# A change to a kernel

A Trainium2 kernel in raw Bass. Each change is traced through the code before it is run; then its result is given, and at the end why.

## The inputs

From the reference program:

~~~python
kernel_name = 'mk_gnn_preln_d2_gnn_r8_e4c010'
~~~

The reference program's inputs, by name, type and shape:

~~~text
x: float32 [2500, 256]
src: int32 [40000]
dst: int32 [40000]
edge_attr_128: float32 [40000, 128]
edge_attr_64: float32 [40000, 64]
L0_gnn_W1: float32 [256, 256]
L0_gnn_att_src1: float32 [4, 64]
L0_gnn_att_dst1: float32 [4, 64]
L0_gnn_b1: float32 [256]
L0_gnn_W2: float32 [256, 256]
L0_gnn_att_src2: float32 [1, 256]
L0_gnn_att_dst2: float32 [1, 256]
L0_gnn_b2: float32 [256]
L1_gnn_W_node: float32 [256, 128]
L1_gnn_b_node: float32 [128]
L1_gnn_W_edge: float32 [128, 128]
L1_gnn_b_edge: float32 [128]
L1_gnn_W_dist: float32 [64, 128]
L1_gnn_b_dist: float32 [128]
L1_gnn_W_comb: float32 [256, 256]
~~~

## The kernel

This version passes the check below. Parts that the changes do not touch are left out, as marked.

~~~python
from contextlib import ExitStack
import concourse.bass as bass
from concourse import mybir
FP32 = mybir.dt.float32
BF16 = mybir.dt.bfloat16
FP8 = mybir.dt.float8e4
U8 = mybir.dt.uint8
I32 = mybir.dt.int32
ALU = mybir.AluOpType
ACT = mybir.ActivationFunctionType
AX_X = mybir.AxisListType.X
P = 128
N, E = 2500, 40000
D = 256
HID = 128
DE, DC = 128, 64
# ... lines 17 to 27 left out
HALF = 64
HALVES = 2 * EC // HALF
# ... lines 30 to 36 left out
TURN = 8
TURNS = STEPS // TURN
# ... lines 39 to 42 left out
RING = BATCHES * TURN
# ... lines 44 to 55 left out
GROUP = 4
PAIR = 2
PER_ITER = 2 * GROUP
assert PER_ITER == TURN
FIRST_PART = 160
ATTRS = 2 * 2 * GROUP * 128
FIRST_GATHERS = 6
NOW_A, NOW_B = 40, 31
NB = 25
NA = N // NB
HOT = NB + NA
DIV_SHIFT = 16
DIV_MUL = -(-(1 << DIV_SHIFT) // NB)
SHARE = 20
# ... lines 70 to 75 left out
def bcast(ap, dims):
    return bass.AP(tensor=ap.tensor, offset=ap.offset, ap=[ap.ap[0], *dims])
# ... lines 78 to 82 left out
    def link(ins):
        count[0] += 1
        ins.then_inc(sem, 1)
        eng.wait_ge(sem, count[0])
# ... lines 87 to 91 left out
    def take(self, rows, shape, dt=FP32):
        n = 1
        for d in shape:
            n *= d
        words = -(-n * (1 if dt in (U8, FP8) else 2 if dt == BF16 else 4) // 4)
        assert self.at + words <= self.size, (self.at, words, self.size)
        ap = self.flat[0:rows, self.at:self.at + words]
        self.at += words
        if dt != FP32:
            ap = ap.bitcast(dt)[:, 0:n]
        if len(shape) > 1:
            names = [f"d{i}" for i in range(len(shape))]
            ap = ap.rearrange(f"p ({' '.join(names)}) -> p {' '.join(names)}", **dict(zip(names[1:], shape[1:])))
        return ap
# ... lines 106 to 109 left out
    def sb(self, name, shape, dt=FP32, ctx=None):
        return (ctx or self.ctx).enter_context(self.nc.sbuf_tensor(name, shape, dt))
    def ps(self, name, shape, dt=FP32, ctx=None):
        return (ctx or self.ctx).enter_context(self.nc.psum_tensor(name, shape, dt))
    def sem(self, name):
        self.sems.append(self.nc.alloc_semaphore(name=name))
        return self.sems[-1]
    def free_sems(self):
        self.nc.clear_and_free_semaphores(self.sems)
        self.nc.all_engine_barrier()
        self.sems = []
    def dram(self, name, shape, dt=FP32):
        return self.nc.dram_tensor(name, shape, dt).ap()
def keep_for_all(k):
    k.x = k.sb("x_nodes", [P, NT, D])
    k.nodes = k.sb("nodes", [P, NT, D + 12])
    k.ident = k.sb("ident", [P, P])
    k.mirror = k.sb("mirror", [P, P])
    k.iota_n = k.sb("iota_n", [P, P])
    k.no_node = k.sb("no_node", [P, 1])
    k.hot = k.sb("hot", [P, EP], U8)
    k.hot_key = k.sb("hot_key", [P, 1])
    k.minus_key = k.sb("minus_key", [P, 1])
    k.same = k.sb("same", [ER, EC + 1])
    k.stop = k.sb("stop", [ER, EC + 1])
    k.open = k.sb("open", [ER, 2, EC])
    k.row_stop = k.sb("row_stop", [4, 2, ER])
    k.row_first = k.sb("row_first", [ER, 1], I32)
    k.step_tile_p = k.sb("step_tile_p", [VP, VC], I32)
    k.slot = k.sb("slot", [1, STEPS // LIST, LOAD], I32)
    k.need = k.sb("need", [1, STEPS // LIST, LOAD], I32)
    k.msg_slot = k.sb("msg_slot", [1, STEPS // LIST + 1, LOAD], I32)
    k.node_tile_before = k.sb("node_tile_before", [1, STEPS // LIST + 1, LOAD], I32)
    k.tile_src = k.sb("tile_src", [TE, ETP], I32)
    k.step_dst = k.sb("step_dst", [TE, STEPS * 2])
    k.start_at = k.sb("start_at", [P, NT], I32)
    k.w1 = k.sb("w1_ext", [P, 2, D + 12])
    k.w2 = k.sb("w2_ext", [P, 2, D + 3])
    k.wn = k.sb("w_node", [P, 2, HID])
    k.b1 = k.sb("b1_cols", [P, 2])
    k.b2 = k.sb("b2_row", [P, D])
    k.bn = k.sb("bn_row", [P, HID])
# ... lines 152 to 159 stand in the diff
    k.bank = [k.ps(f"bank{i}", [P, 512]) for i in range(8)]
class Rows:
    def __init__(self, k, name, width):
        self.width = width
        self.ring = k.ring[:, 0:2 * RING * width].rearrange("p (s c) -> p s c", c=width)
        self.pairs = k.ring[:, 0:2 * RING * width].rearrange("p (s c) -> p s c", c=2 * width)
        self.landing = [k.sem(f"{name}landing{n}") for n in range(LANDING)]
        self.landed = k.sem(name + "landed")
    def report(self, pool, t):
        pool.wait_ge(self.landing[t % LANDING], 16 * (t // LANDING + 1))
        pool.sem_inc(self.landed, 1)
    def gather(self, k, pool, table_dram, t):
        if t >= BEHIND:
            self.report(pool, t - BEHIND)
        pool.indirect_dma_start(self.ring[:, t % (2 * RING), :], None, table_dram,
                                bass.IndirectOffsetOnAxis(ap=k.tile_src[:, t:t + 1], axis=0)
                                ).then_inc(self.landing[t % LANDING], 16)
    def pair(self, slot):
        return self.pairs[:, bass.ds(slot, 1), :].rearrange("p a c -> p (a c)")
def prepare_edges(k, block, room, src, dst):
    k.dst_rows = k.dram("dst_rows", [ETP, TE], I32)
    k.src_rows = k.dram("src_rows", [ETP, TE], I32)
    k.src_ab = k.dram("src_ab", [2, EC, ER], U8)
    k.spread = {4: k.dram("spread4", [EP, 8]), 1: k.dram("spread1", [EP, 2])}
    iota_i = room.take(P, [NPAD], I32)
    iota_f = iota_i.bitcast(FP32)
    part_i = room.take(P, [1], I32)
    part_f = room.take(P, [1])
    node_i = room.take(P, [NT], I32)
    node_f = room.take(P, [NT])
    pair_i = room.take(KEY_ROWS, [KEYS // 2], I32)
    step_i = room.take(VP, [VC], I32)
    step_f = room.take(VP, [VC])
    last_i = room.take(KEY_ROWS, [KEYS], I32)
    last_f = room.take(KEY_ROWS, [KEYS])
    key_i = room.take(KEY_ROWS, [KEYS // 2], I32)
    key_f = room.take(KEY_ROWS, [KEYS // 2])
    dst_w = room.take(ER, [EC + 2], I32)
    src_i = room.take(ER, [EC], I32)
# ... lines 199 to 272 left out
        link = chain(pool, pool_chain)
# ... lines 274 to 295 left out
    def _(sp):
# ... lines 297 to 326 left out
        for i in range(4):
            for part, (first, count) in enumerate(((NB, NA), (0, NB))):
                row = k.src_ab[part].rearrange("j r -> (j r)")[i * n:(i + 1) * n]
                sp.dma_start(k.hot[first:first + count, i * n:(i + 1) * n],
                             bass.AP(tensor=row.tensor, offset=row.offset, ap=[[0, count], [1, n]])
                             ).then_inc(hot_in[i], 16)
        sp.wait_ge(zero_ready, 1)
        for width, at in ((8, k.spread[4]), (2, k.spread[1])):
            sp.dma_start(at.rearrange("(p j) c -> p (j c)", p=ER).rearrange("p (n j) -> p n j", j=EC),
                         bcast(zeros, [[0, width], [1, EC]])).then_inc(k.zero_out, 16)
        sp.dma_start(k.parts_dram[ET * P:TILES * P, 0:EC], zeros).then_inc(k.zero_out, 16)
        sp.dma_start(k.parts_dram[ET * P:TILES * P, EC:D + HID], zeros[:, 0:D + HID - EC]).then_inc(k.zero_out, 16)
# ... lines 339 to 375 left out
    def early_tables(dve):
        link = links[0]
# ... lines 378 to 380 left out
        link(dve.tensor_tensor(k.hot_key[:, :], k.hot_key[:, :], part_f, ALU.add))
# ... lines 382 to 384 left out
        link(dve.tensor_tensor(win, step_f, ps_steps[0:VP, :], ALU.subtract))
        link(dve.tensor_scalar(win, win, float(P), None, ALU.mult))
    def step_lists(dve):
        link = links[0]
        link(dve.memset(tab_f, 0.0))
        link(dve.tensor_copy(tab_f[:, 0, 0:STEPS], ps_list))
        link(dve.tensor_tensor(tab_f[:, 1, SUM_LAG:STEPS + SUM_LAG], iota_f[0:1, 0:STEPS], tab_f[:, 0, 0:STEPS],
                               ALU.subtract))
# ... lines 393 to 395 left out
        link(dve.tensor_scalar(k.need[:, :, :].rearrange("a i s -> a (i s)"), tab_f[:, 0, 0:STEPS], 2.0, 2.0, ALU.mult,
                               ALU.add))
# ... lines 398 to 400 left out
        for n, (ring, (factor, shift), to) in enumerate((
                (RING, BY_RING, k.slot[:, :, :].rearrange("a i s -> a (i s)")),
# ... lines 403 to 406 left out
            link(dve.scalar_tensor_tensor(to, whole, -float(ring), pair, ALU.mult, ALU.add))
    @block.vector
    def _(dve):
        link = chain(dve, dve_chain)
# ... lines 411 to 421 left out
        link(dve.tensor_tensor(key_f, key_i, pair_i, ALU.add))
# ... lines 423 to 429 left out
        dve.scalar_tensor_tensor(src_f[:, 1, :], src_q, -float(NB), src_i, ALU.mult, ALU.add).then_inc(ab_ready, 1)
# ... lines 431 to 446 left out
    def beside(dve, v):
        link = links[0]
# ... lines 449 to 453 left out
        elif v == 1:
            link(dve.tensor_scalar(k.stop[:, :], k.same[:, :], -1.0, -NEG, ALU.add, ALU.mult))
# ... lines 456 to 461 left out
        elif v == 4:
            link(dve.tensor_reduce(rowflag[:, 1:2], k.stop[:, 1:1 + EC], AX_X, ALU.min))
            dve.tensor_copy(rowflag4, bcast(rowflag, [[1, 2], [0, 4]])).then_inc(flag_ready, 1)
            dve.wait_ge(flag_ready, 1)
            dve.sem_inc(k.tables_ready, 1)
        elif v == 5:
# ... lines 468 to 470 left out
            dve.tensor_tensor(dst_vf, dst_v, bass.AP(tensor=win.tensor, offset=win.offset,
                                                     ap=[win.ap[0], [1, VC], [0, 2], [0, TE]]),
                              ALU.subtract).then_inc(v_ready, 1)
# ... lines 474 to 484 left out
    def compare(dve, i):
        if i % (SHARES // 2) == 0:
            dve.wait_ge(hot_in[i * 2 // SHARES], 32)
        part = k.hot[0:HOT, i * SHARE * P // 2:(i + 1) * SHARE * P // 2]
        dve.tensor_scalar(part.bitcast(FP8), part, k.hot_key[0:HOT, :], None, ALU.is_equal, saturate=False).then_inc(k.hot_ready, 1)
    def compare_scalar(act, i):
        if i == EARLY_SHARES or i % (SHARES // 4) == 0:
            act.wait_ge(hot_in[i * 4 // SHARES], 32)
        part = k.hot[0:HOT, i * SHARE * P:(i + 1) * SHARE * P]
        away = k.step_ex[0:HOT, 0:SHARE * P // 2].bitcast(BF16)
        act.wait_ge(k.key_ready, 1)
        at_least(act, k.hot_rest, i - EARLY_SHARES)
        act.activation(away, part, ACT.Abs, bias=k.minus_key[0:HOT, :]).then_inc(k.away_ready, 1)
        act.wait_ge(k.away_ready, i - EARLY_SHARES + 1)
        act.activation(part.bitcast(FP8), away, ACT.Relu, bias=1.0, scale=-1.0, saturate=False).then_inc(k.hot_rest, 1)
    def find_starts(dve):
        link = links[0]
        node_b = bcast(node_f, [[1, NT], [0, TE]])
        dve.wait_ge(rows_in, 16 * NT)
        link(dve.tensor_tensor(cmp, rows, node_b, ALU.is_lt))
        link(dve.tensor_reduce(count, cmp, AX_X, ALU.add))
        link(dve.tensor_tensor(cmp, rows, node_b, ALU.is_equal))
        link(dve.tensor_reduce(has, cmp, AX_X, ALU.max))
        link(dve.scalar_tensor_tensor(start, node_tile_f, float(TE), count, ALU.mult, ALU.add))
        link(dve.tensor_scalar(has, has, -float(SKIP), float(SKIP), ALU.mult, ALU.add))
        dve.tensor_tensor(k.start_at[:, :], start, has, ALU.add).then_inc(k.start_ready, 1)
    return rest_tensor, beside, compare_scalar, find_starts
def at_least(eng, sem, value):
    if not isinstance(value, int) or value > 0:
        eng.wait_ge(sem, value)
def rolled(eng, n, body, by=1):
    body(0)
    if by > 1:
        rounds = (n - 2) // by
        with eng.Fori(0, rounds) as r:
            for i in range(by):
                body(by * r + i + 1)
        for it in range(by * rounds + 1, n):
            body(it)
        return
    with eng.Fori(1, n - 1) as it:
        body(it)
    body(n - 1)
def rolled_ring(eng, body):
    full = ROLLED // BATCHES
    body(0, 0)
    with eng.Fori(1, BATCHES) as i:
        body(i, i)
    with eng.Fori(1, full) as o:
        with eng.Fori(0, BATCHES) as i:
            body(BATCHES * o + i, i)
    with eng.Fori(0, ROLLED - BATCHES * full) as i:
        body(BATCHES * full + i, i)
    for it in range(ROLLED, TURNS):
        body(it, it % BATCHES)
def still(v, n):
    return not isinstance(v, int) or v < n
def step_list(eng, regs, table, i, n):
    eng.load(regs, table[0:1, bass.ds(i, 1), 0:len(regs)].rearrange("a i s -> a (i s)"))
    return [eng.snap(r, min_val=0, max_val=n - 1) for r in regs]
def load_weights(k, block, room, x, w1, att_s1, att_d1, b1, w2, att_s2, att_d2, b2, w_node, b_node, w_edge, b_edge,
                 w_dist, b_dist, w_comb):
    H = att_s1.shape[0]
    C = D // H
    att = room.take(P, [4, D])
    prod = room.take(P, [2, D])
    we = room.take(DE, [HID])
# ... lines 552 to 559 stand in the diff
    loaded = k.sem("w_loaded")
    turned = k.sem("w_turned")
    turned_out = k.sem("w_turned_out")
    folded = k.sem("w_folded")
    dve_chain = k.sem("w_chain")
    k.x_in = [k.sem(f"x_in{i}") for i in range(NT // GROUP)]
    k.w1_ready = k.sem("w1_ready")
    links = []
    def everywhere(ap, n):
        return bass.AP(tensor=ap.tensor, offset=ap.offset, ap=[[0, P], [1, n]])
    @block.scalar
    def _(act):
        act.wait_ge(preset, 1)
        for c in range(2):
            act.dma_start(k.w1[:, c, 0:H * (C + 1)].rearrange("p (h n) -> p h n", h=H)[:, :, 0:C],
                          w1[c * P:(c + 1) * P, :].rearrange("p (h n) -> p h n", h=H)).then_inc(w1_in, 16)
        for n, a in enumerate((att_s1, att_d1)):
            act.dma_start(att[:, n, :], everywhere(a, D)).then_inc(w1_in, 16)
        act.wait_ge(k.last_in, 16)
        act.wait_ge(k.src_in, 16)
        for n in range(NT // GROUP):
            first, whole = GROUP * n, min(GROUP, NT - 1 - GROUP * n)
            act.dma_start(k.x[:, first:first + whole, :],
                          x[first * P:(first + whole) * P, :].rearrange("(i p) c -> p i c", p=P)
                          ).then_inc(k.x_in[n], 16)
        act.dma_start(k.x[0:NLAST, NT - 1, :], x[(NT - 1) * P:N, :]).then_inc(k.x_in[NT // GROUP - 1], 16)
    def other_weights(act):
        for n, a in enumerate((att_s2, att_d2)):
            act.dma_start(att[:, 2 + n, :], everywhere(a, D)).then_inc(loaded, 16)
        for c in range(2):
            act.dma_start(k.b1[:, c:c + 1], b1[c * P:(c + 1) * P].rearrange("(n a) -> n a", a=1)
                          ).then_inc(loaded, 16)
        act.dma_start(k.b2[:, :], everywhere(b2, D)).then_inc(loaded, 16)
        act.dma_start(k.bn[:, :], everywhere(b_node, HID)).then_inc(loaded, 16)
        act.dma_start(k.w_dist[DC:DC + 1, :], b_dist.rearrange("(a n) -> a n", a=1)).then_inc(loaded, 16)
        act.dma_start(be, b_edge.rearrange("(n a) -> n a", a=1)).then_inc(loaded, 16)
        act.dma_start(k.w2[:, :, 0:D], w2.rearrange("(c p) n -> p c n", p=P)).then_inc(loaded, 16)
        act.dma_start(k.wn[:, :, :], w_node.rearrange("(c p) n -> p c n", p=P)).then_inc(loaded, 16)
        act.dma_start(k.w_comb1[:, :], w_comb[0:HID, :]).then_inc(loaded, 16)
        act.dma_start(wc2, w_comb[HID:2 * HID, :]).then_inc(loaded, 16)
        act.dma_start(we, w_edge).then_inc(loaded, 16)
        act.dma_start(k.w_dist[0:DC, :], w_dist).then_inc(loaded, 16)
    @block.vector
    def _(dve):
        link = chain(dve, dve_chain)
        links.append(link)
# ... lines 606 to 613 stand in the diff
        for n in range(2):
            for c in range(2):
                link(dve.tensor_tensor(prod[:, c, :].rearrange("p (h n) -> p h n", h=H),
                                       k.w1[:, c, 0:H * (C + 1)].rearrange("p (h n) -> p h n", h=H)[:, :, 0:C],
                                       att[:, n, :].rearrange("p (h n) -> p h n", h=H), ALU.mult))
            link(dve.tensor_reduce(k.w1[:, :, H * (C + 1) + H * n:H * (C + 1) + H * (n + 1)],
                                   prod.rearrange("p c (h n) -> p c h n", h=H), AX_X, ALU.add))
        dve.sem_inc(k.w1_ready, 1)
    def fold_tensor(pe):
        pe.wait_ge(loaded, 16 * 14)
# ... lines 624 to 630 stand in the diff
        for n in range(2):
            link(dve.tensor_tensor(prod, k.w2[:, :, 0:D], bcast(att[:, 2 + n, :], [[0, 2], [1, D]]), ALU.mult))
            link(dve.tensor_reduce(k.w2[:, :, D + 1 + n:D + 2 + n], prod.rearrange("p c (h n) -> p c h n", h=1), AX_X,
                                   ALU.add))
        dve.wait_ge(turned, 1)
# ... lines 636 to 648 stand in the diff
    cols = w.shape[2]
    norm = sums_in < 2
    table = k.nodes[:, :, 0:cols]
    width = D + heads if heads else cols
    inv = room.take(P, [NT, max(sums_in, 1)])
    stats = room.take(P, [NT, 6])
    mv = room.take(P, [NT, 2])
    rstd = room.take(P, [NT])
    shift = room.take(P, [NT])
    eps = room.take(P, [1])
    h = room.take(P, [2, D])
    ht = room.take(P, [2, 2, P])
    ps_t = [k.bank[i][:, 0:2 * P].rearrange("p (c n) -> p c n", n=P) for i in range(2)]
    ps_o = [k.bank[2 + i][:, 0:cols] for i in range(2)]
    aggr = k.sem(name + "aggr")
    root = k.sem(name + "root")
    normed = k.sem(name + "normed")
    h_ready = k.sem(name + "h_ready")
    h_turned = k.sem(name + "h_turned")
    ht_ready = k.sem(name + "ht_ready")
    projected = k.sem(name + "projected")
    out_ready = k.sem(name + "out_ready")
    stored = k.sem(name + "stored")
    alpha_out = k.sem(name + "alpha_out")
    dve_chain = k.sem(name + "chain")
    stat_chain = k.sem(name + "stat_chain")
    scaled = k.sem(name + "scaled")
    CH = 4
    AT_ONCE = 4
    groups = NT // AT_ONCE
    links = []
    def prepare(dve, g):
        for v in range(AT_ONCE * g, AT_ONCE * (g + 1)):
            if x_ready and v % AT_ONCE == 0:
                dve.wait_ge(x_ready[g], 32 if g == groups - 1 else 16)
            if sums_in:
                dve.wait_ge(scaled, v + 1)
            dve.bn_stats(stats[:, v, :], x_in[:, v, :]).then_inc(stat_chain, 1)
            if sums_in and v + 2 < NT:
                add_sums(dve, v + 2)
# ... lines 689 to 691 left out
    def add_sums(dve, v):
        dve.scalar_tensor_tensor(x_in[:, v, :], k.nodes[:, v, 0:D], inv[:, v, :], x_in[:, v, :], ALU.mult,
                                 ALU.add).then_inc(scaled, 1)
# ... lines 695 to 702 left out
        link = chain(dve, dve_chain)
# ... lines 704 to 718 left out
    def _(act):
        def deviation(g):
            few = slice(AT_ONCE * g, AT_ONCE * (g + 1))
            act.wait_ge(aggr, AT_ONCE * (g + 1) + 1)
            act.activation(rstd[:, few], mv[:, few, 1], ACT.Sqrt, bias=eps).then_inc(root, 1)
        def body(it):
            for t in range(AT_ONCE):
# ... lines 726 to 729 left out
                at_least(act, projected, v - 1)
                act.activation(ht[:, s, :, :], ps_t[s], ACT.Copy).then_inc(ht_ready, 1)
        def relu(v, s):
            act.wait_ge(normed, v // AT_ONCE + 1)
            at_least(act, h_turned, v - 1)
            act.activation(h[:, s, :], x_in[:, v, :], ACT.Relu, bias=shift[:, v:v + 1],
                           scale=rstd[:, v:v + 1]).then_inc(h_ready, 1)
        def body_sums(it):
            for t in range(AT_ONCE):
                v, s = AT_ONCE * it + t, t % 2
                act.wait_ge(h_turned, v + 1)
                at_least(act, projected, v - 1)
                act.activation(ht[:, s, 0, :], ps_t[s][:, 0, :], ACT.Relu, bias=k.b1[:, 0:1])
                act.activation(ht[:, s, 1, :], ps_t[s][:, 1, :], ACT.Relu, bias=k.b1[:, 1:2]).then_inc(ht_ready, 1)
# ... lines 744 to 760 left out
    def _(pe):
        def turn(v, s):
            pe.wait_ge(h_ready, v + 1)
            at_least(pe, ht_ready, v - 1)
# ... lines 765 to 767 left out
        def project(v, s):
            pe.wait_ge(ht_ready, v + 1)
            at_least(pe, out_ready, v - 1)
# ... lines 771 to 776 left out
        def body(it):
            if middle and it == 2:
                middle(pe)
            for t in range(AT_ONCE):
                v, s = AT_ONCE * it + t, t % 2
                if not isinstance(v, int) or v + 1 < NT:
# ... lines 783 to 790 left out
    def _(dve):
        link = links[0]
        def keep(v, s):
# ... lines 794 to 796 left out
            dve.tensor_tensor(to, ps_o[s], bias, ALU.add).then_inc(out_ready, 1)
        def scale(v, s):
            at_least(dve, h_turned, v - 1)
            tile = bass.ds(v, 1)
            sums = x_in[:, tile, :].rearrange("p a (h c) -> p (a h) c", h=sums_in)[:, :, 0:D // sums_in]
            dve.tensor_tensor(h[:, s, :].rearrange("p (h c) -> p h c", h=sums_in), sums,
                              bcast(inv[:, tile, :].rearrange("p a c -> p (a c)"), [[1, sums_in], [0, D // sums_in]]),
# ... lines 804 to 810 left out
        def body(it):
            for t in range(AT_ONCE):
                v, s = AT_ONCE * it + t, t % 2
                if not norm and (not isinstance(v, int) or v + 2 < NT):
# ... lines 815 to 832 left out
        if not heads:
            dve.memset(k.nodes[:, :, HID:D], 0.0)
    return out_ready, alpha_out, stored, 16 * (NT // CH)
def edge_weights(k, name, H, block, room, alpha, table, step_ex, table_dram, rows, gathered, spread_out, attributes,
# ... lines 837 to 849 left out
    rest = room.take(HOT, [H, NB])
    parts = room.take(HOT, [3, H, NB], BF16)
# ... lines 852 to 876 left out
    def sem(n):
        return k.sem(name + n)
# ... lines 879 to 888 left out
    def store_halves(eng, n):
        row, at = n // (HALVES // 2), n % (HALVES // 2) * HALF
        tiles = ex_rows.rearrange("(s c) h q -> c s h q", c=HALVES // 2)[n // 2]
        eng.dma_start(tiles[:, :, n % 2 * HALF:(n % 2 + 1) * HALF], ex[row:ER:2, :, at:at + HALF]).then_inc(ex_out, 16)
# ... lines 893 to 946 left out
    def _(pe):
        pe.wait_ge(split, 7)
        for g in range(groups):
# ... lines 950 to 955 left out
            at_least(pe, summed, g + 1 - PICKS)
            for j in range(G):
                columns = hot[0:HOT, (g * G + j) * P:(g * G + j + 1) * P]
                for n in range(3):
                    last = pe.matmul(pick[g % PICKS][:, j, :, :], columns, parts[:, n, :, :], start=n == 0, stop=n == 2)
# ... lines 961 to 988 left out
    def _(dve):
        link = chain(dve, dve_chain)
# ... lines 991 to 995 left out
        link(dve.tensor_scalar(away, k.ident[0:NB, 0:NB], -1.0, -NEG, ALU.add, ALU.mult))
# ... lines 997 to 999 left out
        once(dve.tensor_copy(rest, tab[:, :, 0:H].rearrange("a b h -> a h b")))
        for n in range(3):
            once(dve.tensor_copy(parts[:, n, :, :], rest))
            if n < 2:
                once(dve.tensor_tensor(rest, rest, parts[:, n, :, :], ALU.subtract))
        dve.tensor_copy(parts[0:NB, 0, :, :], bcast(away, [[0, H], [1, NB]])).then_inc(split, 1)
# ... lines 1006 to 1011 left out
        for c in range(W):
            last = dve.tensor_tensor_scan(full[:, c, :], k.same[:, 0:EC], sparse[:, :, c], first[:, c:c + 1],
                                          ALU.mult, ALU.add)
        link(last)
        dve.wait_ge(summed, groups)
        for h in range(H):
            last = dve.tensor_tensor_scan(backwards(max_rows[:, :, h]), backwards(k.stop[:, 1:EC + 1]),
                                          backwards(as_t[:, h, :]), NEG, ALU.add, ALU.max)
        link(last)
        dve.tensor_copy(local[:, 0, :], max_rows[:, 0, :]).then_inc(local_ready, 1)
        for h in range(H):
            last = dve.tensor_tensor_scan(F[:, h, :], k.stop[:, 0:EC], as_t[:, h, :], NEG, ALU.add, ALU.max)
# ... lines 1024 to 1026 left out
        link(dve.tensor_tensor_scan(across[:, 0, 1:ER + 1], k.row_stop[0:H, 1, :], small_r[0:H, 0:ER], NEG,
                                    ALU.add, ALU.max))
# ... lines 1029 to 1033 left out
        for h in range(H):
            last = dve.scalar_tensor_tensor(max_rows[:, :, h], k.open[:, 1, :], carry[:, 0, h:h + 1],
                                            max_rows[:, :, h], ALU.add, ALU.max)
# ... lines 1037 to 1039 left out
        link(dve.tensor_tensor_scan(across[:, 1, 1:ER + 1], k.row_stop[0:H, 0, :], small_f[0:H, 0:ER], NEG,
                                    ALU.add, ALU.max))
# ... lines 1042 to 1045 left out
        for h in range(H):
            last = dve.scalar_tensor_tensor(F[:, h, :], k.open[:, 0, :], carry[:, 1, h:h + 1], F[:, h, :],
                                            ALU.add, ALU.max)
# ... lines 1049 to 1051 left out
        dve.tensor_tensor(F, F, own_d, ALU.add)
        link(dve.tensor_tensor(score, as_t, own_d, ALU.add))
        dve.scalar_tensor_tensor(F, F, SLOPE, F, ALU.mult, ALU.max)
        link(dve.scalar_tensor_tensor(score, score, SLOPE, score, ALU.mult, ALU.max))
        link(dve.tensor_tensor(score, score, F, ALU.subtract))
# ... lines 1057 to 1061 left out
        dve.tensor_tensor(self_e, alpha[:, :, 0:H], alpha[:, :, H:W], ALU.add)
        link(dve.tensor_tensor(node_max, node_max, alpha[:, :, H:W], ALU.add))
        dve.scalar_tensor_tensor(node_max, node_max, SLOPE, node_max, ALU.mult, ALU.max)
        link(dve.scalar_tensor_tensor(self_e, self_e, SLOPE, self_e, ALU.mult, ALU.max))
        dve.tensor_tensor(self_e, self_e, node_max, ALU.subtract).then_inc(self_ready, 1)
        dve.wait_ge(self_done, 1)
        dve.wait_ge(stored, all_stored)
        for h in range(H):
            loop = table[:, :, h * (D // H + 1):(h + 1) * (D // H + 1)]
            dve.tensor_tensor(loop, loop, bcast(self_x[:, :, h], [[H, NT], [0, D // H + 1]]), ALU.mult)
# ... lines 1072 to 1078 left out
class Attributes:
    def __init__(self, k, name, first_tile):
        self.first_tile = first_tile
        room = (k.x[0:TE, 0:NT - 1, :].rearrange("p i c -> p (i c)")[:, (NT - 1) * D - ATTRS:] if first_tile == 0
                else k.hot[0:TE, 0:4 * ATTRS].bitcast(FP32))
        self.sb = room.rearrange("p (g n t c) -> p g n t c", g=2, n=2, t=GROUP)
        self.ready = [k.sem(f"{name}attrs_in{g}") for g in range(2)]
    def load_last(self, k, sp):
        at = bass.ds((ET - 1) * TE, LAST_EDGES)
        sp.dma_start(self.sb[0:LAST_EDGES, 0, 0, 0, :], k.ea[at, :]).then_inc(self.ready[0], 16)
        sp.dma_start(self.sb[0:LAST_EDGES, 0, 1, 0, 0:DC], k.ed[at, :]).then_inc(self.ready[0], 16)
    def load(self, k, sp, n, g):
        at = bass.ds((self.first_tile + GROUP * n) * TE, GROUP * TE)
        sp.dma_start(self.sb[:, g, 0, :, :], k.ea[at, :].rearrange("(t p) c -> p t c", p=TE)
                     ).then_inc(self.ready[g], 16)
        sp.dma_start(self.sb[:, g, 1, :, 0:DC], k.ed[at, :].rearrange("(t p) c -> p t c", p=TE)
                     ).then_inc(self.ready[g], 16)
def sum_messages(k, name, H, block, room, table_dram, acc, step_ex, rows, gathered, attributes, first_tile, tiles):
    cols = D + H
    SUMS = 4
    iters = tiles // PER_ITER
    has_last = tiles % PER_ITER
    assert has_last in (0, 1) and ROLLED <= iters and iters + has_last < TURNS
    def sem(n):
        return k.sem(name + n)
    MSGS = 4
    onehot = room.take(TE, [MSGS, 2, P])
    step_dst = k.step_dst[:, :].rearrange("p (v n) -> p v n", n=2)
    ps = [k.bank[i][:, 0:cols] for i in range(SUMS)]
    attrs = attributes.sb
    attrs_t = room.take(DE, [2, 2, P])
    parts = room.take(P, [2, PAIR, D + HID])
    ps_t = [k.bank[4 + i][:, 0:2 * P].rearrange("p (n c) -> p n c", c=P) for i in range(2)]
    ps_p = [k.bank[6 + i][:, 0:D + HID] for i in range(2)]
    onehot_ready = sem("onehot_ready")
    msg_ready = sem("msg_ready")
    summed = sem("summed_step")
    added = sem("added")
    preset = sem("preset")
    preset_zero = sem("preset_zero")
    x_in = sem("x_in")
# ... lines 1120 to 1126 stand in the diff
        def load(n, g):
# ... lines 1128 to 1134 stand in the diff
        if first_tile > 0:
            sp.wait_ge(k.ex_used, 1)
            sp.dma_start(k.x[:, 0:NT - 1, :], k.x_dram[0:(NT - 1) * P, :].rearrange("(i p) c -> p i c", p=P)
                         ).then_inc(x_in, 16)
        def body(it):
            for g in range(2):
                n = 2 * it + g
                for h in range(2):
                    store(2 * n + h, h)
                if not isinstance(n, int) or n + 2 < 2 * iters:
                    load(n + 2, g)
        rolled(sp, iters, body)
# ... lines 1147 to 1153 stand in the diff
        if first_tile > 0:
            sp.wait_ge(x_in, 16)
    @block.scalar
    def _(act):
        act.wait_ge(k.ex_used, 1)
        def copy_turned(u, j):
            act.wait_ge(turned, u + 1)
            at_least(act, parts_made, u - 1)
            act.activation(attrs_t[:, j % 2, :, 0:TE], ps_t[j % 2][:, :, 0:TE], ACT.Copy).then_inc(turned_out, 1)
        def copy_parts(u, j, it):
            act.wait_ge(parts_made, u + 1)
# ... lines 1165 to 1171 stand in the diff
                copy_parts(PER_ITER * it + j, j, it)
        rolled(act, iters, body)
        if has_last:
            copy_turned(PER_ITER * iters, 0)
            copy_parts(PER_ITER * iters, 0, iters)
    @block.gpsimd
    def _(pool):
        for t in range(gathered, TILES):
            if t == 2 * RING - SPARE:
                pool.wait_ge(k.ex_used, 1)
            if t >= 2 * RING and t % 2 == 0:
                pool.wait_ge(summed, t // 2 - RING + NT)
            rows.gather(k, pool, table_dram, t)
        for t in range(TILES - BEHIND, TILES):
            rows.report(pool, t)
    @block.tensor
    def _(pe):
        pe.wait_ge(preset, 2)
        pe.wait_ge(k.ex_used, 1)
        def turn(u, j, it):
            pe.wait_ge(attributes.ready[j // GROUP], 32 * it + 32)
            at_least(pe, turned_out, u - 1)
            for n in range(2):
                last = pe.transpose(ps_t[j % 2][:, n, 0:TE], attrs[:, j // GROUP, n, j % GROUP, :],
                                    k.ident[0:TE, 0:TE])
# ... lines 1197 to 1206 stand in the diff
        def body(it, batch):
            slots = step_list(pe, slot_regs, k.slot, it, RING)
            for s in range(TURN):
                v, b = TURN * it + s, s % SUMS
                if still(v, tiles):
                    turn(v, s, it)
                pe.wait_ge(onehot_ready, v + 1)
                if H > 1:
                    pe.wait_ge(msg_ready, v + 1 if still(v, PAIRS) else PAIRS)
                else:
                    need = pe.value_load(k.need[0:1, bass.ds(it, 1), s:s + 1].rearrange("a i s -> a (i s)"), min_val=2,
                                         max_val=TILES)
                    pe.wait_ge(rows.landed, need)
                at_least(pe, added, v + 1 - SUMS)
                pair = rows.pair(slots[s])
                for n in range(2):
                    last = pe.matmul(ps[b], onehot[:, s % MSGS, n, :], pair[:, n * cols:(n + 1) * cols],
                                     start=n == 0, stop=n == 1)
                last.then_inc(summed, 1)
                if still(v, tiles):
                    products(v, s)
        rolled_ring(pe, body)
    @block.vector
    def _(dve):
        regs = [dve.alloc_register(f"{name}tile{s}") for s in range(LIST)]
        for n in range(2):
            dve.memset(attrs[:, n, 1, :, DC:], 0.0).then_inc(preset_zero, 1)
        dve.wait_ge(preset_zero, 2)
        dve.memset(attrs[:, 0, 1, :, DC:DC + 1], 1.0).then_inc(preset, 1)
        dve.memset(attrs[:, 1, 1, :, DC:DC + 1], 1.0).then_inc(preset, 1)
        def add(v, b, at):
            dve.wait_ge(summed, v + 1)
# ... lines 1239 to 1244 stand in the diff
                v, m = TURN * it + s, s % MSGS
                step = bass.ds(v, 1)
                dst = step_dst[:, step, :].rearrange("p a n -> p (a n)")
                at_least(dve, summed, v + 1 - MSGS)
                if H > 1:
                    dve.tensor_tensor(onehot[:, m, :, :], bcast(k.iota_n[0:TE, :], [[0, 2], [1, P]]),
                                      bcast(dst, [[1, 2], [0, P]]), ALU.is_equal).then_inc(onehot_ready, 1)
                    if still(v, PAIRS):
                        pair = rows.pair(TURN * batch + s).rearrange("p (x c) -> p x c", c=D // H + 1)
                        weights = step_ex.rearrange("p (v n) h -> p v (n h)", n=2)[:, step, :].rearrange("p a x -> p (a x)")
                        dve.wait_ge(rows.landed, 2 * v + 2)
                        dve.tensor_tensor(pair, pair, bcast(weights, [[1, 2 * H], [0, D // H + 1]]),
                                          ALU.mult).then_inc(msg_ready, 1)
                else:
                    weights = step_ex.rearrange("p (v n) -> p v n", n=2)[:, step, :].rearrange("p a n -> p (a n)")
                    for n in range(2):
# ... lines 1261 to 1266 stand in the diff
                    for i in range(s * NT // TURN, (s + 1) * NT // TURN):
                        dve.wait_ge(x_in, 16)
                        dve.tensor_tensor(k.x[:, i, :], k.x[:, i, :], k.b2[:, :], ALU.add)
        rolled_ring(dve, body)
        before = step_list(dve, regs[0:SUM_LAG], k.node_tile_before, STEPS // LIST, NT)
        for v in range(STEPS - SUM_LAG, STEPS):
            add(v, v % SUMS, bass.ds(before[v + SUM_LAG - STEPS], 1))
def attention_layer(k, name, H, x_in, sums_in, w, first_tile, tiles, gathered, inputs=None):
    width = D + H
    table = k.nodes[:, :, 0:width]
    alpha = k.nodes[:, :, width:width + 2 * H]
    table_dram = k.dram(name + "table_dram", [NPAD, width])
    spread_out = k.sem(name + "spread_out")
    early = Room(k.work[:, :])
    with k.nc.Block() as block:
        rows = Rows(k, name, width)
        ones_row = early.take(P, [width + 2 * H])
        ones_set = k.sem(name + "ones_set")
        @block.gpsimd
        def _(pool):
            pool.memset(ones_row, 0.0).then_inc(ones_set, 1)
            pool.wait_ge(ones_set, 1)
            pool.memset(ones_row[:, D // H:width:D // H + 1], 1.0).then_inc(ones_set, 1)
        between = middle = x_ready = find_starts = fold = beside = behind = None
        if inputs:
            edges_room = Room(k.ring[:, 0:(2 * RING - SPARE) * ROW])
            weights_room = Room(k.ring[:, (2 * RING - SPARE) * ROW:])
            src, dst, x, *weights = inputs
            k.last_in, k.src_in = k.sem("last_in"), k.sem("src_in")
            fold_first, other_weights, *fold = load_weights(k, block, weights_room, x, *weights)
            rest_tensor, beside, compare_scalar, find_starts = prepare_edges(k, block, edges_room, src, dst)
            def between():
                block.vector(fold_first)
            def behind(act):
                for i in range(EARLY_SHARES, SHARES):
                    compare_scalar(act, i)
                other_weights(act)
            middle = rest_tensor
            x_ready = k.x_in
# ... lines 1306 to 1326 left out
        sum_messages(k, name + "s_", H, block, Room(k.work[:, :]), table_dram, table, step_ex, rows, gathered,
                     attributes, first_tile, tiles)
# ... lines 1329 to 1334 left out
    for it in range(1 + (ROLLED - 1) // by * by, TURNS):
        body(it)
def edge_network(k, table_dram, out):
    acc = k.nodes[:, :, 0:D]
    HELD = TURN
# ... lines 1340 to 1342 left out
    THIRDS = MSG_RING // TURN
    FEW = 5
    room = Room(k.ring[:, :])
    small = Room(k.work[:, :])
    with k.nc.Block() as block:
        def sem(name):
            return k.sem("e_" + name)
        node = room.take(TE, [HELD, 2, HID])
        parts = room.take(P, [HELD, 2, D + HID])
        msg = room.take(TE, [MSG_RING, 2 * D])
        gated = small.take(TE, [GATED, 2, HID])
        gated_t = small.take(HID, [2, 2, TE])
# ... lines 1355 to 1358 left out
        square = parts.rearrange("p s n c -> p (s n c)")[:, 0:NT * D].rearrange("p (i c) -> p i c", c=D)
# ... lines 1360 to 1380 left out
        def _(sp):
            def body(it):
                for s in range(TURN):
                    v = TURN * it + s
                    if still(v, PAIRS):
                        at_least(sp, z_ready, v + 1 - HELD)
                        sp.dma_start(parts[:, s, :, :],
# ... lines 1388 to 1408 left out
        def _(act):
            def copy_turned(v, s):
                act.wait_ge(turned, v + 1)
                at_least(act, combined, v - 1)
                act.activation(gated_t[:, s % 2, :, :], ps_t[s % 2], ACT.Copy).then_inc(turned_out, 1)
            def tanh(v, s, slot):
                act.wait_ge(z_ready, v + 1)
                at_least(act, summed, v - MSG_RING + NT)
                act.activation(msg[:, slot, :], z[:, s % 2, :], ACT.Tanh).then_inc(msg_ready, 1)
            def body(it, third):
                for s in range(TURN):
                    v = TURN * it + s
                    if still(v + 1, PAIRS):
                        copy_turned(v + 1, s + 1)
                    if (not isinstance(v, int) or v > 0) and still(v - 1, PAIRS):
                        tanh(v - 1, s + 1, (TURN * third + s - 1) % MSG_RING)
# ... lines 1425 to 1437 left out
        def _(pe):
            def turn(v, s):
                pe.wait_ge(gated_ready, v + 1)
                at_least(pe, turned_out, v - 1)
# ... lines 1442 to 1444 left out
            def combine(v, s):
                pe.wait_ge(turned_out, v + 1)
                at_least(pe, z_ready, v - 1)
# ... lines 1448 to 1451 left out
            def scatter(v, s, slot):
                b = s % SUMS
                pe.wait_ge(msg_ready, v + 1 if still(v, PAIRS) else PAIRS)
                pe.wait_ge(onehot_ready, v + 1)
                at_least(pe, added, v + 1 - SUMS)
                pair = msg[:, bass.ds(slot, 1), :].rearrange("p a c -> p (a c)")
# ... lines 1458 to 1462 left out
            def body(it):
                slots = step_list(pe, regs, k.msg_slot, it, MSG_RING)
                for s in range(TURN):
                    v = TURN * it + s
                    if still(v + 1, PAIRS):
                        turn(v + 1, s + 1)
                    if still(v, PAIRS):
                        combine(v, s)
                    if not isinstance(v, int) or v >= PLACE_LAG:
                        scatter(v - PLACE_LAG, (s - PLACE_LAG) % TURN, slots[s])
# ... lines 1473 to 1475 left out
            for s in range(PLACE_LAG):
                scatter(STEPS - PLACE_LAG + s, TURN - PLACE_LAG + s, slots[s])
        @block.vector
        def _(dve):
            link = chain(dve, dve_chain)
            regs = [dve.alloc_register(f"e_tile{s}") for s in range(LIST)]
            def gate(v, s, it):
# ... lines 1483 to 1485 left out
                at_least(dve, turned, v + 1 - GATED)
                dve.tensor_tensor(gated[:, s % GATED, :, :], node[:, r, :, :], parts[0:TE, r, :, D:D + HID],
                                  ALU.mult).then_inc(gated_ready, 1)
            def add_part(v, s):
                dve.wait_ge(combined, v + 1)
                at_least(dve, msg_ready, v - 1)
                dve.tensor_tensor(z[:, s % 2, :].rearrange("p (n c) -> p n c", n=2),
                                  ps_z[s % 2].rearrange("p (n c) -> p n c", n=2), parts[0:TE, s % HELD, :, 0:D],
                                  ALU.add).then_inc(z_ready, 1)
            def place(v, s):
                at_least(dve, summed, v + 1 - MSGS)
                dst = step_dst[:, bass.ds(v, 1), :].rearrange("p a n -> p (a n)")
                dve.tensor_tensor(onehot[:, s % MSGS, :, :], bcast(k.iota_n[0:TE, :], [[0, 2], [1, P]]),
                                  bcast(dst, [[1, 2], [0, P]]), ALU.is_equal).then_inc(onehot_ready, 1)
            def add(v, s, at):
                dve.wait_ge(summed, v + 1)
                at_least(dve, added, v)
                to = acc[:, at, :].rearrange("p a c -> p (a c)")
                dve.tensor_tensor(to, ps_s[s % SUMS], to, ALU.add).then_inc(added, 1)
            def body(it):
                before = step_list(dve, regs, k.node_tile_before, it, NT)
                for s in range(TURN):
                    v = TURN * it + s
                    if still(v + 2, PAIRS):
                        gate(v + 2, s + 2, it + (s + 2) // TURN)
                    if still(v, PAIRS):
                        add_part(v, s)
                    place(v, s)
                    if not isinstance(v, int) or v >= SUM_LAG:
                        add(v - SUM_LAG, (s - SUM_LAG) % TURN, bass.ds(before[s], 1))
            link(dve.memset(acc[:, :, 0:HID], 0.0))
# ... lines 1517 to 1520 left out
            for v in range(STEPS - SUM_LAG, STEPS):
                add(v, v % TURN, bass.ds(before[v + SUM_LAG - STEPS], 1))
            dve.wait_ge(added, STEPS)
            for i in range(0, NT, FEW):
                dve.wait_ge(square_ready, i // FEW + 1)
                last = dve.tensor_reduce(norm[:, i:i + FEW], square[:, i:i + FEW, :], AX_X, ALU.add)
            link(last)
            dve.tensor_tensor(norm[:, NT - 1:NT], norm[:, NT - 1:NT], k.no_node[:, :], ALU.add).then_inc(squared, 1)
            dve.wait_ge(rooted, 1)
            link(dve.reciprocal(norm, norm))
            for i in range(NT):
                dve.scalar_tensor_tensor(k.x[:, i, :], acc[:, i, :], norm[:, i:i + 1], k.x[:, i, :], ALU.mult,
                                         ALU.add).then_inc(done, 1)
def graph_kernel(nc, x, src, dst, edge_attr_128, edge_attr_64, w1, att_s1, att_d1, b1, w2, att_s2, att_d2, b2,
                 w_node, b_node, w_edge, b_edge, w_dist, b_dist, w_comb, out):
    with ExitStack() as ctx:
        k = Kernel(nc, ctx)
        k.alpha_dram = {4: k.dram("alpha4", [NPAD, 8]), 1: k.dram("alpha1", [NPAD, 2])}
        node_dram = k.dram("node_dram", [NPAD, HID])
# ... lines 1540 to 1543 left out
        k.parts_dram = k.dram("parts_dram", [TILES * P, D + HID])
# ... lines 1545 to 1571 left out
~~~

## The check

Each version is built for the chip and then run in the instruction-level simulator with its race detector on. The run must end, and the outputs must be finite and agree with the reference within bounds. A version can fail by a data race, a semaphore race, a deadlock, NaN or inf, wrong values, a read of memory that it has not written, or a refusal by the build. The simulator fills memory that was never written with NaN and refuses most reads of bytes that still belong to an earlier tile.

## Change 1, to the kernel above

~~~diff
--- before.py
+++ after.py
@@ -152,8 +152,7 @@
     k.w_edge_comb = k.sb("w_edge_comb", [DE, D])
     k.w_comb1 = k.sb("w_comb1", [HID, D])
     k.w_dist = k.sb("w_dist_ext", [DC + 1, HID])
-    k.bias3 = k.sb("bias3", [DC + 1, D], BF16)
-    k.ones3 = k.sb("ones3", [DC + 1, P], BF16)
+    k.bias = k.sb("bias_row", [P, D])
     k.ring = k.sb("ring", [P, 2 * RING * ROW])
     k.work = k.sb("work", [P, 3900])
     k.step_ex = k.sb("step_ex", [TE, ETP * 4])
@@ -552,8 +551,6 @@
     wet = room.take(HID, [DE])
     wc2 = room.take(HID, [D])
     be = room.take(HID, [1])
-    rest = room.take(DC + 1, [D])
-    part = room.take(DC + 1, [D], BF16)
     pt, pw, pb = k.bank[4][:, 0:DE], k.bank[5][:, 0:D], k.bank[5][:, D:2 * D]
     preset = k.sem("w_preset")
     w1_in = k.sem("w1_in")
@@ -606,8 +603,6 @@
         dve.memset(k.x[:, NT - 1, :], 0.0).then_inc(preset, 1)
         dve.memset(k.w1[:, :, C:H * (C + 1):C + 1], 0.0)
         dve.memset(k.w2[:, :, D:D + 1], 0.0)
-        link(dve.memset(k.bias3[:, :], 0.0))
-        dve.memset(k.ones3[:, :], 1.0)
     def fold_first(dve):
         link = links[0]
         dve.wait_ge(w1_in, 16 * 4)
@@ -624,7 +619,7 @@
         pe.transpose(pt, we, k.ident[:, :]).then_inc(turned, 1)
         pe.wait_ge(turned_out, 1)
         pe.matmul(pw, wet, wc2, start=True, stop=True)
-        pe.matmul(pb[0:DC + 1, :], bcast(be, [[0, DC + 1]]), wc2, start=True, stop=True).then_inc(folded, 1)
+        pe.matmul(pb, bcast(be, [[0, P]]), wc2, start=True, stop=True).then_inc(folded, 1)
     def fold_vector(dve):
         link = links[0]
         dve.wait_ge(loaded, 16 * 14)
@@ -636,13 +631,7 @@
         dve.tensor_copy(wet, pt).then_inc(turned_out, 1)
         dve.wait_ge(folded, 1)
         dve.tensor_copy(k.w_edge_comb[:, :], pw)
-        link(dve.tensor_copy(rest, pb[0:DC + 1, :]))
-        link(dve.tensor_copy(k.bias3[0:1, :], rest[0:1, :]))
-        for n in range(2):
-            link(dve.tensor_copy(part, rest))
-            link(dve.tensor_tensor(rest, rest, part, ALU.subtract))
-            row = 32 * (n + 1)
-            link(dve.tensor_copy(k.bias3[row:row + 1, :], rest[row:row + 1, :]))
+        dve.tensor_copy(k.bias[:, :], pb)
     return fold_first, other_weights, fold_tensor, fold_vector
 def project_nodes(k, name, block, room, x_in, sums_in, w, heads, table_dram, bias, bias_set=None, x_ready=None,
                   between=None, middle=None, beside=None, behind=None):
@@ -1120,7 +1109,8 @@
     turned = sem("turned")
     turned_out = sem("turned_out")
     parts_made = sem("parts_made")
-    parts_ready = sem("parts_ready")
+    gates_ready = sem("gates_ready")
+    sums_ready = sem("sums_ready")
     parts_out = [sem(f"parts_out{g}") for g in range(2)]
     @block.sync
     def _(sp):
@@ -1128,7 +1118,8 @@
             at_least(sp, turned, GROUP * (n - 1))
             attributes.load(k, sp, n, g)
         def store(n, g):
-            sp.wait_ge(parts_ready, PAIR * (n + 1))
+            sp.wait_ge(gates_ready, PAIR * (n + 1))
+            sp.wait_ge(sums_ready, PAIR * (n + 1))
             at = bass.ds((first_tile + PAIR * n) * P, PAIR * P)
             sp.dma_start(k.parts_dram[at, :].rearrange("(t p) c -> p t c", p=P),
                          parts[:, g, :, :]).then_inc(parts_out[g], 16)
@@ -1147,7 +1138,8 @@
         if has_last:
             sp.wait_ge(turned, GROUP * (2 * iters - 1))
             attributes.load_last(k, sp)
-            sp.wait_ge(parts_ready, PER_ITER * iters + 1)
+            sp.wait_ge(gates_ready, PER_ITER * iters + 1)
+            sp.wait_ge(sums_ready, PER_ITER * iters + 1)
             sp.dma_start(k.parts_dram[(ET - 1) * P:ET * P, :], parts[:, 0, 0, :]).then_inc(parts_out[0], 16)
         sp.wait_ge(parts_out[0], 16 * (2 * iters + has_last))
         sp.wait_ge(parts_out[1], 16 * 2 * iters)
@@ -1165,7 +1157,8 @@
             slot = j // PAIR % 2
             if j % PAIR == 0:
                 at_least(act, parts_out[slot], 16 * (2 * it + j // GROUP))
-            act.activation(parts[:, slot, j % PAIR, :], ps_p[j % 2], ACT.Copy).then_inc(parts_ready, 1)
+            act.activation(parts[:, slot, j % PAIR, D:D + HID], ps_p[j % 2][:, D:D + HID], ACT.Copy
+                           ).then_inc(gates_ready, 1)
         def body(it):
             for j in range(PER_ITER):
                 copy_turned(PER_ITER * it + j, j)
@@ -1197,10 +1190,10 @@
             last.then_inc(turned, 1)
         def products(u, j):
             pe.wait_ge(turned_out, u + 1)
-            at_least(pe, parts_ready, u - 1)
+            at_least(pe, gates_ready, u - 1)
+            at_least(pe, sums_ready, u - 1)
             ea_t, ed_t = attrs_t[:, j % 2, 0, :], attrs_t[0:DC + 1, j % 2, 1, :]
-            pe.matmul(ps_p[j % 2][:, 0:D], k.ones3[:, :], k.bias3[:, :], start=True, stop=False)
-            pe.matmul(ps_p[j % 2][:, 0:D], ea_t, k.w_edge_comb[:, :], start=False, stop=True)
+            pe.matmul(ps_p[j % 2][:, 0:D], ea_t, k.w_edge_comb[:, :], start=True, stop=True)
             pe.matmul(ps_p[j % 2][:, D:D + HID], ed_t, k.w_dist[:, :], start=True, stop=True
                       ).then_inc(parts_made, 1)
         slot_regs = [pe.alloc_register(f"{name}slot{s}") for s in range(LIST)]
@@ -1239,6 +1232,13 @@
             at_least(dve, added, v)
             to = acc[:, at, :].rearrange("p a c -> p (a c)")
             dve.tensor_tensor(to, ps[b], to, ALU.add).then_inc(added, 1)
+        def add_bias(u, j, it):
+            dve.wait_ge(parts_made, u + 1)
+            slot = j // PAIR % 2
+            if j % PAIR == 0:
+                at_least(dve, parts_out[slot], 16 * (2 * it + j // GROUP))
+            dve.tensor_tensor(parts[:, slot, j % PAIR, 0:D], ps_p[j % 2][:, 0:D], k.bias[:, :], ALU.add
+                              ).then_inc(sums_ready, 1)
         def body(it, batch):
             before = step_list(dve, regs, k.node_tile_before, it, NT)
             for s in range(TURN):
@@ -1261,6 +1261,8 @@
                         last = dve.tensor_scalar(onehot[:, m, n, :], k.iota_n[0:TE, :], dst[:, n:n + 1],
                                                  weights[:, n:n + 1], ALU.is_equal, ALU.mult)
                     last.then_inc(onehot_ready, 1)
+                if (not isinstance(v, int) or v > 0) and still(v - 1, tiles):
+                    add_bias(v - 1, (s - 1) % TURN, it)
                 if not isinstance(v, int) or v >= SUM_LAG:
                     add(v - SUM_LAG, (s - SUM_LAG) % SUMS, bass.ds(before[s], 1))
                 if first_tile > 0 and isinstance(v, int) and v >= STEPS - TURN:
~~~

### Trace

1. Hunks in order.
- SBUF: `bias3` and `ones3` go, and `k.bias` [P, D] fp32 comes.
- Room words `rest` and `part` go, along with their memsets.
- `fold_tensor` writes all of `pb` (bank 5, columns 256..511).
- `fold_vector` copies `pb` to `k.bias`.
- `parts_ready` becomes `gates_ready` and `sums_ready`. `store` and the last store wait on both.
- ACT copies only columns D:D+HID of `ps_p` (banks 6 and 7).
- `products` waits on both semaphores and drops the ones matmul.
- DVE gains `add_bias`, called for v-1 in every step.

2. Space. Removed per partition: 256*2 + 128*2 = 768 bytes. Added: 256*4 = 1024 bytes. Growth is 256 bytes. The total needs `BATCHES`, `EP` and `ETP`, whose lines are left out, so no sum can be formed. The room shrinks. One more semaphore per layer is against the 256 on the core, of which some are reserved, and `free_sems` exists to return them.

3. Is the new weight fold legal? `pe.matmul(pb, bcast(be, [[0, P]]), wc2, start=True, stop=True)` has K = HID = 128, M = 128 and N = 256, with fp32 output inside bank 5. Its start clears the written-bits of that bank, but `pw` next to it is already a finished single-matmul group, and nothing accumulates on it later. Data survives the clear. Every row of `pb` is b_edge @ wc2, the row the old three-part sum reproduced. `dve.wait_ge(folded, 1)` stands on the second matmul, and matmuls complete in order, so both copies read finished data.

4. Who writes `k.bias` before the first read? `dve.tensor_copy(k.bias[:, :], pb)` is on the DVE queue without an increment. The reader is also DVE, in `sum_messages`. The DRAIN does not protect a same-engine read-after-write, so the gap matters. Between them stand linked DVE instructions in `edge_weights`, such as `link(dve.tensor_tensor(node_max, node_max, alpha[:, :, H:W], ALU.add))`, each waited for. The increment of a later DVE instruction on the strict FIFO follows the copy. The same covers `w_edge_comb` for PE, which waits for `preset` 2 from DVE.

5. Indices of `add_bias`.
- it=0, s=0: v is the integer 0, so the call is skipped.
- it=0, s=1: u=0, j=0, slot 0, bank 6, `parts_out[0]` threshold 0 so no wait; `parts_made` 1.
- s=3: u=2, j=2, slot 1.
- s=5: j=4, slot 0, threshold 16, which is the first store of slot 0.
- s=7: j=6, slot 1, threshold 16.
- it=1, s=0: u=7, j=7, slot 1, bank 7. `it` is one too high here, but j % PAIR is 1, so it is unused.
- it=1, s=1: u=8, j=0, threshold 32, the second store of slot 0.

Thresholds match ACT's `copy_parts`.

6. The last tile. Its bias is added when v = tiles. `assert ... iters + has_last < TURNS` guarantees that turn exists, and `still(v - 1, tiles)` stops after it. In the rolled part, `ROLLED <= iters` keeps v-1 below tiles. The count of `sums_ready` ends at tiles, as `store` needs.

7. Could the new DVE wait close a cycle? At step v DVE waits for `parts_made` v, i.e. PE's products(v-1). PE step v-1 needs `onehot_ready` v and, where H > 1, `msg_ready` v (at most `PAIRS`), both issued earlier on DVE. It needs `sums_ready` v-2, given by add_bias(v-3) at DVE step v-2. It also needs `added` v-4, i.e. add(v-5), issued at DVE step v-5+SUM_LAG. That must be at most v-1, so SUM_LAG must be at most 4. Its value is in lines left out, so no deadlock is shown by the printed lines. `parts_out` waits at j=4 need the store of u=0,1, whose gates and sums are issued earlier. SP's loads wait only on `turned`, which PE reaches without later DVE work. No cycle appears beyond that bound.

8. Is `parts` written safely by two engines? ACT writes columns 256..383 and DVE writes 0..255, disjoint bytes. The DMA waits for both semaphores: `sp.wait_ge(gates_ready, PAIR * (n + 1))` and `sp.wait_ge(sums_ready, PAIR * (n + 1))`. Each writer waits for `parts_out[slot]` before reuse. SBUF is closed.

9. Is bank 6 or 7 safe among the three engines? PE against readers: products(u) waits for both semaphores at u-1, so tile u-2, the same bank's previous user, has been read by both. That pair is ordered.

Now ACT against DVE. For u=0 ACT runs `act.wait_ge(parts_made, u + 1)` and then reads `ps_p[0][:, D:D + HID]`. DVE runs `dve.wait_ge(parts_made, u + 1)` and reads `ps_p[0][:, 0:D]`. Both are bank 6, all four quadrants, and both are released by the same increment. ACT does not wait on `sums_ready`, and DVE does not wait on `gates_ready`. Columns are disjoint, but the Trainium skill's PSUM page counts a collision by bank and quadrant, not by address, and includes ScalarE read against VectorE read. It reports wrong data for the readers.

10. Does anything else separate those reads? DVE may be late because it builds a one-hot and a message first, but that is timing, not order. For u=1 the pair meets in bank 7 and for u=8 in bank 6 again. At j even both may also be freed by the same `parts_out`. In the old code a single `act.activation(parts[:, slot, j % PAIR, :], ps_p[j % 2], ACT.Copy)` was the bank's only reader, so this overlap is new.

11. Numerics. The old path was ones times the three bf16 parts plus the product. The new one is an fp32 add of the full row. The first matmul now has `start=True`, so it overwrites stale data. The D:D+HID matmul with start clears bits after the first group has stopped. Values agree.

12. Weighing. Indices, counts, first writes and the SBUF side hold, and the deadlock bound rests on an unseen constant. The one unclosed point is the unordered ACT and DVE access to one PSUM bank, met at the first tile of the first layer. Both are reads on disjoint columns, so a detector that only pairs reads with writes would stay silent; this keeps a pass well possible. By the chip's rule it is a bank conflict, and the forecast is that it is reported as a data race.

Verdict before the run: it fails with a data race (chance of passing: 46 in 100).

### Result

The version failed with a data race.

~~~text
PsumBankConflict: PSUM bank conflict (core 0): Activation READ(bank6) and the earlier DVE READ(bank6) both use PSUM bank 6, partitions 0-31, and nothing orders them: the earlier instruction is DVE instruction #302 and engine Activation is only synchronized with DVE instructions through #299.
Prior Instruction I-6053 : DVE TensorTensor wait:S[as_parts_made]>=1 out=[dt.float32@work_set+1536:[[3900, 128], [1, 256]]] in=[dt.float32@bank6_set:[[512, 128], [1, 256]], dt.float32@bias_row_set:[[256, 128], [1, 256]]] op=AluOpType.add  update:S[as_sums_ready]++1
Current Instruction I-2769 : ACT Activation wait:S[as_parts_made]>=1 out=[dt.float32@work_set+1792:[[3900, 128], [1, 128]]] in=[dt.float32@bank6_set+256:[[512, 128], [1, 128]], 0, 1, 0] func=ActivationFunctionType.Copy  update:S[as_gates_ready]++1
~~~

## Trying a fix

Steps 9 and 10 found this fault. The message pairs the ACT read of `bank6_set+256` (I-2769) with DVE `add_bias` (I-6053), both released by `as_parts_made` >= 1. Activation is synchronized with DVE only through #299, and the read is #302.

~~~diff
--- before.py
+++ after.py
@@ -1235,4 +1235,5 @@
         def add_bias(u, j, it):
             dve.wait_ge(parts_made, u + 1)
+            dve.wait_ge(gates_ready, u + 1)
             slot = j // PAIR % 2
             if j % PAIR == 0:
~~~

ACT now reads the bank first and DVE follows on `gates_ready`; PE overwrites it only after both counts, so all three engines are ordered in both layers. ACT's copy of tile u needs no later `add_bias`: its `parts_out` waits concern stores of earlier tiles. No space is added. What remains is the unseen `SUM_LAG`, which must be at most 4, and faults that the early stop may have hidden. A pass is likely. Chance of passing: 85 in 100.

The patched version passed the check.

The pass confirms that ACT's read now comes before DVE's in each tile's bank, and that the added wait closes no cycle in the check; the patched version was not run on a chip. This cures the fault. It keeps the divided copy and gives up only the overlap of the two reads of one tile. The older `parts_made` wait in `add_bias` stays, though `gates_ready` now implies it. The printed lines show no other place to mend.

## Why change 1 failed

The deciding rule is in the Trainium skill's PSUM page: two engines conflict by bank and quadrant, whatever the columns, read against read included. Before the change, ACT's single copy of all of `ps_p[j % 2]` was the only reader. A chip would be harmed when the reads overlap: the page measures that pair as raising `PSUM_COLLISION`, with mostly wrong data for the readers.

The trace in hindsight. Steps 9 and 10 decided it.

Step 7 is false in "SP's loads wait only on `turned`". In SP's `body`, `load(n + 2, g)` is issued after two stores; `load(2, 0)` stands behind `store(1, 1)`, which waits for both `gates_ready` and `sums_ready` at 4. These counts need only tiles 0 to 3, so no cycle follows.

Step 1 is loose in two places. The memsets that go belong to `k.bias3` and `k.ones3`; the room words `rest` and `part` had none. `add_bias` is also not called in every step: it is skipped at v = 0, as step 5 says, and after v = `tiles`, as step 6 says.

Step 7's bound on `SUM_LAG` rested on left-out lines. The patched version keeps DVE's `parts_made` wait at the same place and passes, so that doubt closes for the check. It also builds with the same `k.bias`, which closes the space question of step 2. No second fault was named.

To carry over. When a change divides the reading of a PSUM tile between ScalarE and VectorE, check that one engine waits for the other's read of that bank and quadrant; disjoint columns, read-only access and a shared wait on the matmul do not order them.
